# A change to a kernel

A Trainium2 kernel in raw Bass. Each change is traced through the code before it is run; then its result is given, and at the end why.

## The inputs

The reference program's inputs, by name, type and shape:

~~~text
L0_attn_x: float32 [32, 256, 128]
L0_attn_qn_w: float32 [128]
L0_attn_qn_b: float32 [128]
L0_attn_q_w: float32 [128, 128]
L0_attn_q_b: float32 [128]
L0_attn_kvn_w: float32 [128]
L0_attn_kvn_b: float32 [128]
L0_attn_kv_w: float32 [128, 256]
L0_attn_kv_b: float32 [256]
L0_attn_out_w: float32 [128, 128]
L0_attn_out_b: float32 [128]
L0_attn_ln_w: float32 [8]
L0_attn_ln_b: float32 [8]
L0_attn_rh_w: float32 [128, 1]
L0_attn_rh_b: float32 [1]
L0_ffn_routing_token: float32 [128]
L0_ffn_gamma_light: float32 [128]
L0_ffn_w1_light: float32 [128, 64]
L0_ffn_b1_light: float32 [64]
L0_ffn_w2_light: float32 [64, 128]
L0_ffn_b2_light: float32 [128]
L0_ffn_gamma_heavy: float32 [128]
L0_ffn_w1_heavy: float32 [128, 512]
L0_ffn_b1_heavy: float32 [512]
L0_ffn_w2_heavy: float32 [512, 128]
L0_ffn_b2_heavy: float32 [128]
L1_attn_W_qkv: float32 [384, 128]
L1_attn_b_qkv: float32 [384]
L1_ffn_norm_scale: float32 [128]
L1_ffn_gate_w: float32 [32, 128]
L1_ffn_gate_b: float32 [32]
L1_ffn_w1: float32 [32, 256, 128]
L1_ffn_b1: float32 [32, 256]
L1_ffn_w2: float32 [32, 128, 128]
L1_ffn_b2: float32 [32, 128]
~~~

## The kernel

This version passes the check below. Parts that the changes do not touch are left out, as marked.

~~~python
import numpy as np
import concourse.bass as bass
from concourse import mybir
from contextlib import ExitStack
F32 = mybir.dt.float32
BF16 = mybir.dt.bfloat16
I32 = mybir.dt.int32
U32 = mybir.dt.uint32
ALU = mybir.AluOpType
ACT = mybir.ActivationFunctionType
AXX = mybir.AxisListType.X
P = 128
# ... lines 13 to 97 left out
def ffn_stage(nc, core, tag, dram, clear_slots):
# ... lines 99 to 110 left out
    with ExitStack() as ctx:
# ... lines 112 to 136 left out
        cut = sb("route_cut", [NB, SEQ])
# ... lines 138 to 218 left out
        def _(pool):
# ... lines 220 to 222 left out
            pool.sem_inc(hls_used, 2)
# ... lines 224 to 233 left out
        def _(act):
            act.sem_inc(hl_ready, 2)
# ... lines 236 to 271 left out
        def _(dve):
# ... lines 273 to 391 left out
            dve.sem_inc(new_used, 1)
            dve.sem_inc(stats_used, 1)
# ... lines 394 to 416 left out
                last = pe.transpose(bank[4][0:NB, a * P:(a + 1) * P], fac_v[:, :, a], core.ident[:, :])
            last.then_inc(fac_psum, 1)
            pe.wait_ge(slots_ready, 1)
            for n, r in enumerate((slotrow, selrow)):
                for a in range(2):
                    last = pe.transpose(bank[5][:, (2 * n + a) * NB:(2 * n + a + 1) * NB], r[:, a * P:(a + 1) * P],
                                        core.ident[0:NB, 0:NB])
            last.then_inc(slots_psum, 1)
            with pe.Fori(0, NG // 2) as j:
                for u in range(2):
                    g = 2 * j + u
                    pe.wait_ge(pick_ready, g + 1)
                    for half in range(2):
                        pe.wait_ge(xr_ready, 2 * g + NQ + half + 1)
                        for t in range(QT):
                            b, a = 2 * half + t // 2, t % 2
                            last = pe.matmul(bank[0][:, b * P:(b + 1) * P], xr[:, half, t, :],
                                             pick[:, u, 2 * b + a, :], start=(a == 0), stop=(a == 1))
                        last.then_inc(xg_psum, 1)
                    for t in range(GT):
                        last = pe.transpose(bank[1 + t // 4][:, t % 4 * P:(t % 4 + 1) * P], pickw[:, u, t, :],
                                            core.ident[:, :])
                    last.then_inc(pickT_psum, 1)
                    pe.wait_ge(hls_ready, g + 1)
                    for t in range(GT):
                        last = pe.matmul(bank[6 + t // 4][:, t % 4 * P:(t % 4 + 1) * P],
                                         hls[:, u, t * P:(t + 1) * P], w2l[:, :], start=(t % 4 == 0), stop=False,
                                         skip_group_check=True)
                    last.then_inc(hls_used, 1)
                    pe.wait_ge(xg_ready, g + 1)
                    for c in range(HC):
                        if c >= 2:
                            pe.wait_ge(hh_ready, g * HC + c - 1)
                        pe.matmul(bank[4 + c % 2][:, :], w1h[:, c * P:(c + 1) * P], xg[:, :], start=True, stop=True
                                  ).then_inc(hh_psum, 1)
                    pe.wait_ge(hh_ready, g * HC + HC)
                    for b in range(GB):
                        for c in range(HC):
                            last = pe.matmul(bank[3][:, b * P:(b + 1) * P], hh[:, c, b * P:(b + 1) * P],
                                             w2h[:, c, :], start=(c == 0), stop=(c == HC - 1))
                    last.then_inc(y_psum, 1)
                    pe.wait_ge(pickT_ready, 2 * g + 2)
                    pe.wait_ge(y_ready, g + 1)
                    for t in range(GT):
                        last = pe.matmul(bank[6 + t // 4][:, t % 4 * P:(t % 4 + 1) * P], pickT[:, t, :],
                                         y[:, t // 2, :], start=False, stop=True, skip_group_check=True)
                    last.then_inc(out_psum, 1)
def attention_stage(nc, core, tag, dram):
    H, DH = 16, 8
    BT = SEQ // P
    NINE, PARTS = 9, 3
    KR = NINE * DH + PARTS
# ... lines 469 to 475 stand in the diff
    HEAD_EPS = 1e-5
    with ExitStack() as ctx:
        sb = lambda name, shape, dtype=F32: core.sb(f"{tag}_{name}", shape, dtype, ctx)
        sem = lambda name: core.sem(f"{tag}_{name}", ctx)
        bank = core.psum
        B_X, B_PROJ, B_Z, B_MAX, B_ATT, B_PV = 0, 1, 2, (3, 4), (5, 6), 7
        w = sb("w_in", [P, QKR + D])
        w_out = sb("w_out", [P, D])
        norm_w, norm_b = sb("norm_w", [P, 2]), sb("norm_b", [P, 2])
        head_w, head_b = sb("head_w", [P, 1]), sb("head_b", [P, 1])
        rh_b = sb("rh_b", [P, 1])
        bias_in = sb("bias_in_row", [1, QKR + 2 * D])
        brest = sb("bias_rest", [1, QKR + 2 * D])
        bpart = sb("bias_parts", [1, PARTS, QKR + 2 * D], BF16)
        bias = sb("bias_rows", [PARTS, QKR + 2 * D], BF16)
        ones3 = sb("ones3", [PARTS, P], BF16)
        cos, sin = sb("cos", [P, BT, DH]), sb("sin", [P, BT, DH])
        r12, nm12, sfac = sb("ln_ln_scale", [P, NT]), sb("ln_ln_shift", [P, NT]), sb("radius_factor", [P, NT])
        tmp, tmp2 = sb("tmp", [P, NT]), sb("tmp2", [P, NT])
        xn = sb("x_norm", [P, BT, D])
        xT = sb("x_norm_T", [P, BT * P])
        proj = sb("projected", [P, 2, BT, QKR + D])
        by_cos, by_sin = sb("by_cos", [P, BT, 2 * D]), sb("by_sin", [P, BT, 2 * D])
        y = sb("qk_rotated", [P, BT, 2 * D])
        centred, square = sb("centred", [P, BT, 2 * D]), by_cos
        total, total2 = sb("head_total", [P, BT, 2 * H]), sb("head_square_total", [P, BT, 2 * H])
        spread, rstd = sb("head_variance", [P, BT, 2 * H]), sb("head_rstd", [P, BT, 2 * H])
        newton = sb("newton", [P, BT, 2 * H])
        radius, eps_r = sb("radius", [P, BT]), sb("eps_over_radius2", [P, BT])
        z = sb("qk_normed", [P, BT, 2, D])
        zT, zrest = sb("qk_T", [P, 2 * SEQ]), sb("qk_T_rest", [P, 2 * SEQ])
        zpart = sb("qk_parts", [P, 2, PARTS, SEQ], BF16)
        stack_q = [sb(f"q_stack{u}", [KR, H * SEQ], BF16) for u in range(2)]
        stack_k = [sb(f"k_stack{u}", [KR, H * SEQ], BF16) for u in range(2)]
        HH = H // 2
        maxima = sb("maxima", [P, BT, H])
        mpart, mrest = sb("maxima_parts", [HH, 2, PARTS, SEQ], BF16), sb("maxima_rest", [HH, SEQ])
        v1 = sb("v_and_one", [P, 2, BT, H, VC])
        probs = sb("exps", [P, RING, CH * SEQ])
        oT = sb("attended_T", [P, QUAD, SEQ])
        inv = sb("inv_total", [P, BT, H])
        att = sb("attended", [P, BT, D])
        attT = sb("attended_all_T", [P, BT * P])
        bn_raw, bn_new = sb("bn_raw", [P, BT, 6]), sb("bn_new", [P, BT, 2])
        fence, pool_fence, fence_ready = sb("fence", [P, 1]), sb("pool_fence", [P, 2]), sem("fence_ready")
        parts_dram = nc.dram_tensor(f"{tag}_parts", (2, 2, PARTS * P, SEQ), BF16).ap()
        w_loaded, bias_ready, bias_moved, set_up = sem("w_loaded"), sem("bias_ready"), sem("bias_moved"), sem("set_up")
        sqrt_ready, bias_psum, dve_start = sem("sqrt_ready"), sem("bias_psum"), sem("dve_start")
        xn_ready, xT_psum, xT_ready = sem("xn_ready"), sem("xT_psum"), sem("xT_ready")
        proj_psum, proj_ready = sem("proj_psum"), sem("proj_ready")
        cos_done, sin_ready, rope_ready = sem("cos_done"), sem("sin_ready"), sem("rope_ready")
        total_ready, centred_ready, square_ready = sem("total_ready"), sem("centred_ready"), sem("square_ready")
# ... lines 528 to 559 left out
        def _(sp):
# ... lines 561 to 577 left out
            def step(i, u, attend, finish, maxima_, prepare):
# ... lines 579 to 587 left out
                needs = ((parts_stored[1 - u], of_parity(i + 1, 1 - u, 2)), (att_psum, NC * i)) if maxima_ else None
                if attend:
                    maxima_rows(i, u, 1, needs)
                elif maxima_:
                    for s, n in needs:
                        wait(sp, s, n)
                if maxima_:
# ... lines 595 to 607 left out
                if prepare:
# ... lines 609 to 619 left out
        def _(pool):
# ... lines 621 to 623 left out
            def step(i, u, attend, finish, maxima_, prepare):
                if maxima_:
                    wait(pool, pv_done, NC // CH * i)
# ... lines 627 to 632 left out
                if prepare:
# ... lines 634 to 646 left out
        def _(pe):
# ... lines 648 to 654 left out
            def attend_chunk(i, u, c):
                quad, kt, pair = c // 4, c // 2 % 2, c % 2
                wait(pe, exp_ready, NC * i + c - 1)
# ... lines 658 to 663 left out
            def maxima_chunk(i, u, c):
                pair, qt = c // 2, c % 2
                wait(pe, max_ready, NC * (i + 1) + c - 1)
# ... lines 667 to 673 left out
            def pv(i, u, n):
                quad, kt = n // 2, n % 2
                wait(pe, exp_ready, NC * i + 2 * n + 2)
# ... lines 677 to 713 left out
                for quad in range(QUAD):
                    last = pe.transpose(bank[B_Z][:, quad * P:(quad + 1) * P], oT[:, quad, t * P:(t + 1) * P],
                                        core.ident[:, :])
                last.then_inc(o_psum, 1)
            def attended_to_T(b):
                wait(pe, att_ready, BT * (b + 1))
                wait(pe, xT_ready, min(b + 4, NB) if isinstance(b, int) else b + 4)
                for t in range(BT):
                    last = pe.transpose(bank[B_X][:, t * P:(t + 1) * P], att[:, t, :], core.ident[:, :])
                last.then_inc(attT_psum, 1)
            def output(b):
                wait(pe, attT_ready, b + 1)
                wait(pe, proj_ready, BT * (min(b + 4, NB) if isinstance(b, int) else b + 4))
                for t in range(BT):
                    out = bank[B_PROJ][:, t * P:(t + 1) * P]
                    pe.matmul(out, attT[:, t * P:(t + 1) * P], w_out[:, :], start=True, stop=False)
                    last = pe.matmul(out, ones3[:, :], bias[:, QKR + D:], start=False, stop=True)
                last.then_inc(out_psum, 1)
            def maxima_to_T(b, half):
                wait(pe, max_ready, NC * b + NC // 2 * (half + 1))
                if half == 0:
                    wait(pe, attT_ready, b - 1)
                else:
                    wait(pe, mrest_ready, 2 * b + 1)
                for t in range(BT):
                    last = pe.transpose(bank[B_X][0:HH, t * P:(t + 1) * P], maxima[:, t, half * HH:(half + 1) * HH],
                                        core.ident[:, :])
                last.then_inc(max_psum, 1)
            def step(i, u, attend, finish, maxima_, prepare):
                if attend:
                    maxima_to_T(i, 1)
                    wait(pe, v_ready, i + 1)
                for c in range(NC + LAG):
                    if attend and c % (NC // 2) == 0 and c < NC:
                        wait(pe, max_moved[u][c * 2 // NC], of_parity(i, u, PARTS))
                    if attend and c < NC:
                        attend_chunk(i, u, c)
                    if attend and c >= 3 and c % 2 and c // 2 - 1 < NC // 2:
                        pv(i, u, c // 2 - 1)
                    if maxima_ and c >= LAG:
                        if c == LAG:
                            wait(pe, stacked[1 - u], of_parity(i + 1, 1 - u, STACK_DMAS))
                        maxima_chunk(i, 1 - u, c - LAG)
                    if finish and c in (0, 2):
                        o_to_tokens(i - 1, c // 2)
                    if prepare and c == 0:
                        x_to_T(i + 2)
                    if prepare and c in (2, 4):
                        project(i + 2, c // 2 - 1)
                    if finish and c == 4:
                        attended_to_T(i - 1)
                    if finish and c == 6:
# ... lines 766 to 772 stand in the diff
        def _(act):
            act.wait_ge(dve_start, 1)
            act.activation(tmp2[:, :], tmp[:, :], ACT.Sqrt).then_inc(sqrt_ready, 1)
            act.wait_ge(dve_start, 5)
            act.activation(sfac[:, :], tmp[:, :], ACT.Sqrt).then_inc(sqrt_ready, 1)
            act.wait_ge(set_up, 1)
            act.preload_act_table_set("natural_log_exp_and_others")
            def exps(i, u, c):
                wait(act, att_psum, NC * i + c + 1)
                wait(act, pv_done, NC // 2 * i + (c - RING) // 2 + 1)
                act.activation(probs[:, c % RING, :], bank[B_ATT[c % 2]], ACT.Exp, scale=float(1.0 / np.sqrt(DH))
                               ).then_inc(exp_ready, 1)
            def projected(b, u, t):
                wait(act, proj_psum, BT * b + t + 1)
                wait(act, v_ready, b - 1)
                act.activation(proj[:, u, t, :], bank[B_PROJ][:, 0:QKR + D], ACT.Copy).then_inc(proj_ready, 1)
            def attended(i, half):
                wait(act, pv_done, NC // 2 * i + NC // 4 * (half + 1))
                wait(act, o_psum, BT * i)
                act.activation(oT[:, 2 * half:2 * half + 2, :], bank[B_PV], ACT.Copy).then_inc(oT_ready, 1)
            def negated1(b, v, half):
                wait(act, max_psum, 2 * b + half + 1)
                wait(act, max_moved[1 - v][half], of_parity(b - 1, 1 - v, PARTS))
                act.activation(mpart[:, half, 0, :], bank[B_X][0:HH, 0:SEQ], ACT.Copy, scale=-1.0
                               ).then_inc(mpart1_ready, 1)
            def negated2(b, half):
                wait(act, mrest_ready, 2 * b + half + 1)
                act.activation(mpart[:, half, 1, :], mrest[:, :], ACT.Copy).then_inc(mpart2_ready, 1)
            def step(i, u, attend, finish, maxima_, prepare):
                b = i + 2
                if attend:
                    negated1(i, u, 1)
                for c in range(NC):
                    if attend:
# ... lines 807 to 816 stand in the diff
                    if prepare and c in (2, 4):
                        projected(b, u, c // 2 - 1)
                    if finish and c == 4:
                        wait(act, attT_psum, i)
                        act.activation(attT[:, :], bank[B_X][:, 0:BT * P], ACT.Copy).then_inc(attT_ready, 1)
                    if prepare and c == 9:
                        wait(act, centred_ready, b + 1)
                        wait(act, rope_ready, b + 1)
                        act.activation(square[:, :, :], centred[:, :, :], ACT.Square).then_inc(square_ready, 1)
                    if prepare and c == 12:
                        wait(act, spread_ready, b + 1)
                        act.activation(newton[:, :, :], spread[:, :, :], ACT.Ln).then_inc(ln_done, 1)
                        wait(act, ln_done, b + 1)
                        act.activation(rstd[:, :, :], newton[:, :, :], ACT.Exp, scale=-0.5).then_inc(rstd_ready, 1)
                    if attend and c == 10:
                        attended(i, 0)
                    if prepare and c == 15:
                        wait(act, z_psum, b + 1)
                        act.activation(zT[:, :], bank[B_Z], ACT.Identity, scale=head_w[:, :], bias=head_b[:, :]
                                       ).then_inc(zT_ready, 1)
                        wait(act, zT_ready, b + 1)
                        wait(act, parts_stored[1 - u], of_parity(b - 1, 1 - u, 2))
                        act.activation(zpart[:, :, 0, :], zT[:, :].rearrange("p (s t) -> p s t", s=2), ACT.Copy
                                       ).then_inc(part1_ready, 1)
                    if prepare and c == 15:
                        wait(act, rest_ready, b + 1)
                        act.activation(zpart[:, :, 1, :], zrest[:, :].rearrange("p (s t) -> p s t", s=2), ACT.Copy
# ... lines 844 to 849 stand in the diff
            var, mean = core.stats[:, :, 1], core.stats[:, :, 0]
            c0 = Chain(dve, dve_start)
            c0.link(dve.tensor_scalar(tmp[:, :], var, LN_EPS, None, ALU.add))
            dve.wait_ge(sqrt_ready, 1)
            c0.link(dve.reciprocal(r12[:, :], tmp2[:, :]))
            c0.link(dve.tensor_tensor(tmp2[:, :], r12[:, :], var, ALU.mult))
            c0.link(dve.tensor_tensor(tmp[:, :], r12[:, :], tmp2[:, :], ALU.mult))
            c0.link(dve.tensor_scalar(tmp[:, :], tmp[:, :], LN_EPS, None, ALU.add))
            dve.wait_ge(sqrt_ready, 2)
            c0.link(dve.reciprocal(tmp[:, :], sfac[:, :]))
            c0.link(dve.tensor_tensor(r12[:, :], r12[:, :], tmp[:, :], ALU.mult))
            c0.link(dve.scalar_tensor_tensor(nm12[:, :], mean, -1.0, r12[:, :], ALU.mult, ALU.mult))
            dve.wait_ge(w_loaded, 16 * W_LOADS)
            c0.link(dve.memset(bias_in[:, 2 * D:QKR], 0.0))
            dve.wait_ge(bias_psum, 1)
            for cols in (slice(0, 2 * D), slice(QKR, QKR + D)):
                last = dve.tensor_tensor(bias_in[:, cols], bias_in[:, cols], bank[0][0:1, cols], ALU.add)
            c0.link(last)
            for part in range(PARTS):
                left = bias_in if part == 0 else brest
                c0.link(dve.tensor_copy(bpart[:, part, :], left[:, :]))
                if part < 2:
                    c0.link(dve.tensor_tensor(brest[:, :], left[:, :], bpart[:, part, :], ALU.subtract))
            dve.sem_inc(bias_ready, 1)
            dve.tensor_scalar(w[:, 0:D], w[:, 0:D], norm_w[:, 0:1], None, ALU.mult)
            for cols in (slice(D, 2 * D), slice(QKR, QKR + D)):
                dve.tensor_scalar(w[:, cols], w[:, cols], norm_w[:, 1:2], None, ALU.mult)
            dve.memset(ones3[:, :], 1.0)
            for u in range(2):
                dve.memset(stack_q[u][:, :], 1.0)
                dve.memset(stack_k[u][:, :], 1.0)
                dve.memset(v1[:, u, :, :, :], 0.0)
            c0.link(dve.memset(fence[:, :], 0.0))
            for u in range(2):
                last = dve.memset(v1[:, u, :, :, DH:DH + 1], 1.0)
            c0.link(last)
            dve.sem_inc(set_up, 1)
            prep, fin = Chain(dve, dve_chain), Chain(dve, dve_end)
            heads = lambda a: a.rearrange("p t (h d) -> p t h d", d=DH)
            flat_heads = lambda a: a[:, :, :].rearrange("p t (h d) -> p (t h) d", d=DH)
            small = lambda a: a[:, :, :].rearrange("p t h -> p (t h)")
            per_head = lambda a: small(a).unsqueeze(2).broadcast_to([P, BT * 2 * H, DH])
            PREP_LINKS, FIN_LINKS = 10, 3
            def scale(b):
                wait(dve, xT_psum, b)
                for t in range(BT):
                    last = dve.tensor_scalar(xn[:, t, :], core.x[:, bass.ds(b * BT + t, 1), :],
                                             r12[:, bass.ds(b * BT + t, 1)], nm12[:, bass.ds(b * BT + t, 1)],
                                             ALU.mult, ALU.add)
                last.then_inc(xn_ready, 1)
            def divide(b, t):
                wait(dve, o_psum, BT * b + t + 1)
                o = bank[B_Z].rearrange("p (h c) -> p h c", c=VC)
# ... lines 903 to 907 left out
            def add_output(b):
                fin.count = b * FIN_LINKS
                wait(dve, out_psum, b + 1)
                xb = core.x[:, bass.ds(b * BT, BT), :]
                dve.tensor_tensor(xb, xb, bank[B_PROJ][:, 0:BT * P].rearrange("p (t d) -> p t d", d=D), ALU.add
                                  ).then_inc(x_ready, 1)
                wait(dve, x_ready, b + 1)
                dve.memset(fence[:, :], 0.0)
                for t in range(BT):
                    last = dve.bn_stats(bn_raw[:, t, :], core.x[:, bass.ds(b * BT + t, 1), :])
                fin.link(last)
                dve.memset(fence[:, :], 0.0)
                for t in range(BT):
                    last = dve.bn_aggr(bn_new[:, t, :], bn_raw[:, t, :])
                fin.link(last)
                fin.link(dve.tensor_scalar(core.stats[:, bass.ds(b * BT, BT), :], bn_new[:, :, :], 0.0, None, ALU.add))
            def rotate(b, u):
                wait(dve, proj_ready, BT * (b + 1))
                wait(dve, rope_ready, b)
                src, dst = heads(proj[:, u, :, 0:2 * D]), heads(by_sin[:, :, :])
                table = lambda a: a.unsqueeze(2).broadcast_to([P, BT, 2 * H, DH // 2])
                dve.tensor_tensor(dst[:, :, :, 0::2], src[:, :, :, 1::2], table(sin[:, :, 0::2]), ALU.mult)
                dve.tensor_tensor(dst[:, :, :, 1::2], src[:, :, :, 0::2], table(sin[:, :, 1::2]), ALU.mult
                                  ).then_inc(sin_ready, 1)
                prep.count = b * PREP_LINKS
                wait(dve, spread_ready, b)
                prep.link(dve.tensor_tensor(radius[:, :], proj[:, u, :, 2 * D], sfac[:, bass.ds(b * BT, BT)], ALU.mult))
                prep.link(dve.tensor_scalar(radius[:, :], radius[:, :], rh_b[:, :], 1.0 / 100.0, ALU.add, ALU.mult))
                prep.link(dve.tensor_scalar(radius[:, :], radius[:, :], 0.5, 2.0, ALU.max, ALU.min))
                prep.link(dve.scalar_tensor_tensor(eps_r[:, :], radius[:, :], 1.0 / HEAD_EPS, radius[:, :], ALU.mult,
                                                   ALU.mult))
                prep.link(dve.reciprocal(eps_r[:, :], eps_r[:, :]))
            def centre(b):
                wait(dve, rope_ready, b + 1)
                wait(dve, centred_ready, b)
                wait(dve, z_ready, b)
                prep.link(dve.tensor_reduce(small(total), flat_heads(y), AXX, ALU.add))
                dve.scalar_tensor_tensor(flat_heads(centred), per_head(total), -1.0 / DH, flat_heads(y), ALU.mult, ALU.add
                                         ).then_inc(centred_ready, 1)
            def variance(b):
                wait(dve, square_ready, b + 1)
                prep.link(dve.tensor_reduce(small(total2), flat_heads(square), AXX, ALU.add))
                for t in range(BT):
                    last = dve.tensor_scalar(spread[:, t, :], total2[:, t, :], 1.0 / DH, eps_r[:, t:t + 1], ALU.mult,
                                             ALU.add)
                last.then_inc(spread_ready, 1)
            def normalise(b):
                wait(dve, rstd_ready, b + 1)
                prep.link(dve.tensor_tensor(newton[:, :, :], spread[:, :, :], rstd[:, :, :], ALU.mult))
                prep.link(dve.scalar_tensor_tensor(newton[:, :, :], newton[:, :, :], -0.5, rstd[:, :, :], ALU.mult,
                                                   ALU.mult))
                prep.link(dve.scalar_tensor_tensor(rstd[:, :, :], newton[:, :, :], 1.5, rstd[:, :, :], ALU.add, ALU.mult))
                wait(dve, z_psum, b)
                for t in range(BT):
                    for side in range(2):
                        cols = slice(side * D, (side + 1) * D)
                        last = dve.tensor_tensor(
                            z[:, t, side, :].rearrange("p (d h) -> p h d", h=H),
                            centred[:, t, cols].rearrange("p (h d) -> p h d", d=DH),
                            rstd[:, t, side * H:(side + 1) * H].unsqueeze(2).broadcast_to([P, H, DH]), ALU.mult)
                last.then_inc(z_ready, 1)
            def maxima_chunk(i, c):
                pair, qt = c // 2, c % 2
                wait(dve, s_psum, NC * (i + 1) + c + 1)
                wait(dve, max_psum, 2 * i + 1 + c * 2 // NC)
                dve.tensor_reduce(maxima[:, qt, CH * pair:CH * (pair + 1)],
                                  bank[B_MAX[c % 2]].rearrange("p (h k) -> p h k", h=CH), AXX, ALU.max
                                  ).then_inc(max_ready, 1)
            two = lambda a: a[:, :].rearrange("p (s t) -> p s t", s=2)
            def negated1(b, half):
                wait(dve, mpart1_ready, 2 * b + half + 1)
                wait(dve, mpart3_ready, 2 * b + half)
                dve.scalar_tensor_tensor(mrest[:, :], bank[B_X][0:HH, 0:SEQ], -1.0, mpart[:, half, 0, :], ALU.mult,
                                         ALU.subtract).then_inc(mrest_ready, 1)
            def negated2(b, half):
                wait(dve, mpart2_ready, 2 * b + half + 1)
                dve.tensor_tensor(mpart[:, half, 2, :], mrest[:, :], mpart[:, half, 1, :], ALU.subtract
                                  ).then_inc(mpart3_ready, 1)
            def step(i, u, attend, finish, maxima_, prepare):
                b = i + 2
                if attend:
                    negated1(i, 1)
                    negated2(i, 1)
# ... lines 991 to 1014 stand in the diff
                if prepare:
                    wait(dve, part2_ready, b + 1)
                    dve.tensor_tensor(zpart[:, :, 2, :], two(zrest), zpart[:, :, 1, :], ALU.subtract
                                      ).then_inc(part3_ready, 1)
                if not isinstance(i, int) or i + 3 < NB:
                    scale(b + 1)
            scale(0)
            run(dve, step)
def moe_stage(nc, core, tag, dram):
    E, TOPK, FF = 32, 4, P
    LIMIT, ALPHA, EPS = 7.0, 1.702, 1e-5
    NQ = 4
    TQ = NT // NQ
    ST = QUARTER_SLOT_TILES
    GS = 4
    NS = NQ * ST // GS
    NTG = NT // GS
    IPG = GS * TOPK
    NE = NT * E
    ROUND = float(2 ** 23)
    with ExitStack() as ctx:
        sb = lambda name, shape, dtype=F32, c=None: core.sb(f"{tag}_{name}", shape, dtype, c or ctx)
        sem = lambda name: core.sem(f"{tag}_{name}", ctx)
        bank, flat = core.psum, core.all_psum
        w1 = sb("w1", [P, E * 2 * FF])
        w2 = sb("w2", [P, E * D])
        gate_w = sb("gate_w", [P, E])
        gate_b = sb("gate_b", [P, GS, E])
        nscale = sb("norm_scale", [P, 1])
        b1 = sb("b1_rows", [3, E * 2 * FF], BF16)
        b2 = sb("b2_rows", [3, E * D], BF16)
        ones3 = sb("ones3", [3, P], BF16)
        xs_all = sb("x_scaled", [P, NT, D])
        pos = sb("pos", [P, NT, TOPK], I32)
        weight = sb("weight", [P, NT, TOPK])
        keep = sb("keep_scale", [P, NT])
        kshift = sb("keep_shift", [P, NT])
        tile_expert = sb("tile_expert", [1, NQ * ST], I32)
        w_loaded, b_loaded = sem("w_loaded"), sem("b_loaded")
        w_ready, b_ready, b_moved = sem("w_ready"), sem("b_ready"), sem("b_moved")
        dve_done, sqrt_ready, scales_ready = sem("dve_done"), sem("sqrt_ready"), sem("scales_ready")
        xr_ready, xr_kept = sem("xr_ready"), sem("xr_kept")
        xT_psum, xT_ready, gate_psum = sem("xT_psum"), sem("xT_ready"), sem("gate_psum")
        logits_used = sem("logits_used")
        top_ready, exp_ready, member_ready = sem("top_ready"), sem("exp_ready"), sem("member_ready")
        rank_psum, route_ready, expert_psum = sem("rank_psum"), sem("route_ready"), sem("expert_psum")
        expert_row, expert_moved = sem("expert_row"), sem("expert_moved")
        B1_COLS, B2_COLS = E * 2 * FF // P, E * D // P
        with ExitStack() as c2:
            sb2 = lambda name, shape, dtype=F32: sb(name, shape, dtype, c2)
            rs, nm = sb2("rms_scale", [P, NT]), sb2("rms_shift", [P, NT])
            tmp, tmp2, r1 = sb2("tmp", [P, NT]), sb2("tmp2", [P, NT]), sb2("ln_scale", [P, NT])
# ... lines 1067 to 1161 left out
            def _(dve):
# ... lines 1163 to 1187 left out
                dve.sem_inc(b_ready, 1)
# ... lines 1189 to 1197 left out
                dve.sem_inc(logits_used, 2)
# ... lines 1199 to 1375 left out
        def _(pe):
            pe.sem_inc(xsT_psum, 2)
# ... lines 1378 to 1439 left out
        def _(act):
            act.preload_act_table(ACT.Silu)
            act.sem_inc(y_ready, 2)
# ... lines 1443 to 1481 left out
        def _(dve):
            c = Chain(dve, dve_chain)
            dve.sem_inc(hw_ready, 1)
            dve.sem_inc(lin_ready, 2)
            dve.sem_inc(combined, 2)
# ... lines 1487 to 1542 left out
def retention_stage(nc, core, tag, dram):
# ... lines 1544 to 1546 left out
    BT = SEQ // P
    with ExitStack() as ctx:
# ... lines 1549 to 1576 left out
        sum_psum, prod_done, out_done = sem("sum_psum"), sem("prod_done"), sem("out_done")
# ... lines 1578 to 1580 left out
            sp.dma_start(braw[:, :], dram["b_qkv"].rearrange("(p n) -> p n", p=P)).then_inc(b_loaded, 16)
            sp.dma_start(w[:, :], dram["W_qkv_t"]).then_inc(w_loaded, 16)
            sp.dma_start(upto[:, :], dram["upto"]).then_inc(w_loaded, 16)
            sp.dma_start(cos[:, :, :], dram["cos"]).then_inc(w_loaded, 16)
            sp.dma_start(sin[:, :, :], dram["sin"]).then_inc(w_loaded, 16)
            sp.wait_ge(b_ready, 1)
            for part in range(3):
                sp.dma_start(bias[part:part + 1, :], bpart[:, part, :]).then_inc(b_moved, 16)
            sp.wait_ge(b_moved, 48)
        W_LOADS = 4
        @block.vector
        def _(dve):
            var, mean = core.stats[:, :, 1], core.stats[:, :, 0]
            c = Chain(dve, dve_done)
            c.link(dve.tensor_scalar(tmp[:, :], var, LN_EPS, None, ALU.add))
            dve.wait_ge(sqrt_ready, 1)
            c.link(dve.reciprocal(r1[:, :], tmp2[:, :]))
            c.link(dve.scalar_tensor_tensor(nm[:, :], mean, -1.0, r1[:, :], ALU.mult, ALU.mult))
            dve.memset(ones3[:, :], 1.0)
            dve.memset(ones[:, :], 1.0)
            dve.wait_ge(b_loaded, 16)
            for part in range(3):
                left = braw if part == 0 else brest
                c.link(dve.tensor_copy(bpart[:, part, :], left[:, :]))
                if part < 2:
                    c.link(dve.tensor_tensor(brest[:, :], left[:, :], bpart[:, part, :], ALU.subtract))
            dve.sem_inc(b_ready, 1)
            dve.wait_ge(w_loaded, 16 * W_LOADS)
            c.link(dve.memset(fence[:, :], 0.0))
            before, PER_BATCH = c.count, 6
            def scale(b, u):
                if not (isinstance(b, int) and b < 2):
                    dve.wait_ge(xT_psum, b - 1)
                for t in range(BT):
                    last = dve.tensor_scalar(xn[:, u, t, :], core.x[:, bass.ds(b * BT + t, 1), :],
                                             r1[:, bass.ds(b * BT + t, 1)], nm[:, bass.ds(b * BT + t, 1)],
                                             ALU.mult, ALU.add)
                last.then_inc(xn_ready, 1)
            def rotated_half(b, u):
                dve.wait_ge(qkv_ready, b + 2)
                dve.wait_ge(rope_ready, b + 1)
                heads = lambda a: a.rearrange("p t (h d) -> p t h d", d=DH)
                table = lambda a: a.unsqueeze(2).broadcast_to([P, BT, 2 * H, HALF])
                src, dst = heads(qkv[:, u, :, 0:2 * D]), heads(by_sin[:, :, :])
                dve.tensor_tensor(dst[:, :, :, 0:HALF], src[:, :, :, HALF:], table(sin[:, :, 0:HALF]), ALU.mult)
                dve.tensor_tensor(dst[:, :, :, HALF:], src[:, :, :, 0:HALF], table(sin[:, :, HALF:]), ALU.mult
                                  ).then_inc(sin_ready, 1)
            def finish(b, u):
                c.count = before + b * PER_BATCH
                for t in range(BT):
                    dve.wait_ge(sum_psum, BT * b + t + 1)
                    sums = flat[:, (4 + 2 * t) * 512:(6 + 2 * t) * 512].rearrange("p (h e d) -> p h e d", h=H, e=DH)
                    q = qk[:, u, t, 0:D].rearrange("p (h d) -> p h d", d=DH).unsqueeze(2).broadcast_to([P, H, DH, DH])
# ... lines 1634 to 1640 stand in the diff
                c.link(dve.tensor_tensor(core.x[:, bass.ds(b * BT, BT), :], core.x[:, bass.ds(b * BT, BT), :],
                                         acc[:, :, :], ALU.add))
                dve.memset(fence[:, :], 0.0)
                for t in range(BT):
                    last = dve.bn_stats(bn_raw[:, t, :], core.x[:, bass.ds(b * BT + t, 1), :])
                c.link(last)
                dve.memset(fence[:, :], 0.0)
                for t in range(BT):
                    last = dve.bn_aggr(bn_new[:, t, :], bn_raw[:, t, :])
                c.link(last)
# ... lines 1651 to 1657 stand in the diff
            scale(1, 1)
            rotated_half(0, 0)
            with dve.Fori(0, NB // 2 - 1) as j:
                for u in range(2):
                    rotated_half(2 * j + u + 1, 1 - u)
                    scale(2 * j + u + 2, u)
                    finish(2 * j + u, u)
            rotated_half(NB - 1, 1)
            finish(NB - 2, 0)
            finish(NB - 1, 1)
        @block.gpsimd
        def _(pool):
            pool.wait_ge(set_up, 1)
            pool.wait_ge(w_loaded, 16 * W_LOADS)
            heads = lambda a: a.rearrange("p t (h d) -> p t h d", d=DH)
            with pool.Fori(0, NB // 2) as j:
                for u in range(2):
                    b = 2 * j + u
                    pool.wait_ge(qkv_ready, b + 2)
                    pool.tensor_tensor(heads(by_cos[:, :, :]), heads(qkv[:, u, :, 0:2 * D]),
                                       cos[:, :, :].unsqueeze(2).broadcast_to([P, BT, 2 * H, DH]), ALU.mult
# ... lines 1679 to 1685 stand in the diff
                        k = qk[:, u, t, D:2 * D].rearrange("p (h d) -> p h d", d=DH).unsqueeze(2)
                        v = qkv[:, u, t, 2 * D:].rearrange("p (h e) -> p h e", e=DH).unsqueeze(3)
                        last = pool.tensor_tensor(kv[:, u, t, :].rearrange("p (h e d) -> p h e d", h=H, e=DH),
                                                  k.broadcast_to([P, H, DH, DH]), v.broadcast_to([P, H, DH, DH]),
                                                  ALU.mult)
                    last.then_inc(kv_ready, 1)
        @block.scalar
        def _(act):
            act.wait_ge(dve_done, 1)
            act.activation(tmp2[:, :], tmp[:, :], ACT.Sqrt).then_inc(sqrt_ready, 1)
            act.preload_act_table(ACT.Copy)
            with act.Fori(0, NB // 2) as j:
                for u in range(2):
                    b = 2 * j + u
                    act.wait_ge(xT_psum, b + 1)
                    act.activation(xT[:, u, :], bank[u][:, 0:BT * P], ACT.Copy).then_inc(xT_ready, 1)
                    act.wait_ge(qkv_psum, b + 1)
                    act.wait_ge(kv_ready, b + 1)
                    for t in range(BT):
                        last = act.activation(qkv[:, u, t, :], bank[2 + t][:, 0:3 * D], ACT.Copy)
                    last.then_inc(qkv_ready, 1)
        @block.tensor
        def _(pe):
            pe.wait_ge(b_moved, 48)
            pe.wait_ge(set_up, 1)
            def project(b, u):
                pe.wait_ge(xn_ready, b + 1)
                for t in range(BT):
                    last = pe.transpose(bank[u][:, t * P:(t + 1) * P], xn[:, u, t, :], core.ident[:, :])
                last.then_inc(xT_psum, 1)
                pe.wait_ge(xT_ready, b + 1)
                pe.wait_ge(qkv_ready, b + 1)
                for t in range(BT):
                    pe.matmul(bank[2 + t][:, 0:3 * D], xT[:, u, t * P:(t + 1) * P], w[:, :], start=True, stop=False)
                    last = pe.matmul(bank[2 + t][:, 0:3 * D], ones3[:, :], bias[:, :], start=False, stop=True)
                last.then_inc(qkv_psum, 1)
# ... lines 1722 to 1728 stand in the diff
                            pe.matmul(bank[4 + 2 * t + h], ones[:, :], kv[:, u, s, cols], start=(s == 0), stop=False)
                        last = pe.matmul(bank[4 + 2 * t + h], upto[:, :], kv[:, u, t, cols], start=(t == 0), stop=True)
                    last.then_inc(sum_psum, 1)
            project(0, 0)
            with pe.Fori(0, NB // 2 - 1) as j:
                for v in range(2):
                    project(2 * j + 1 + v, 1 - v)
                    running_sums(2 * j + v, v)
            project(NB - 1, 1)
            running_sums(NB - 2, 0)
            running_sums(NB - 1, 1)
def store_stage(nc, core, out_dram):
    with ExitStack() as ctx:
        stored = core.sem("stored", ctx)
        block = ctx.enter_context(nc.Block())
        CH = 8
        @block.sync
        def _(sp):
            for c in range(NT // CH):
                sp.dma_start(out_dram[c * CH * P:(c + 1) * CH * P, :].rearrange("(n p) d -> p n d", p=P),
                             core.x[:, c * CH:(c + 1) * CH, :]).then_inc(stored, 16)
            sp.wait_ge(stored, 16 * (NT // CH))
            sp.wait_ge(core.slots_zeroed, 16 * SLOT_CHUNKS)
def build(nc, ins, out, stages):
    f = {k: v for k, v in ins.items()}
    x_dram = f["L0_attn_x"].rearrange("b n d -> (b n) d")
    out_dram = out.rearrange("b n d -> (b n) d")
    ffn = {k[len("L0_ffn_"):]: v for k, v in f.items() if k.startswith("L0_ffn_")}
    moe = {k[len("L1_ffn_"):]: v for k, v in f.items() if k.startswith("L1_ffn_")}
    moe["before"], moe["partition_no"] = f["before"], f["partition_no"]
    att = {k[len("L0_attn_"):]: v for k, v in f.items() if k.startswith("L0_attn_")}
    att["pair_cos"], att["pair_sin"] = f["pair_cos"], f["pair_sin"]
    ret = {k: f[k] for k in ("cos", "sin", "upto")}
    ret["W_qkv_t"], ret["b_qkv"] = f["L1_attn_W_qkv_t"], f["L1_attn_b_qkv"]
    with ExitStack() as ctx:
        core = Core(nc, ctx)
        load_stage(nc, core, x_dram, f, clear_slots=(1 not in stages))
        core.end_stage()
        if 1 in stages:
            ffn_stage(nc, core, "ffn_a", ffn, clear_slots=True)
            core.end_stage()
        if 2 in stages:
            attention_stage(nc, core, "att", att)
            core.end_stage()
        if 3 in stages:
            ffn_stage(nc, core, "ffn_b", ffn, clear_slots=False)
            core.end_stage()
        if 4 in stages:
            moe_stage(nc, core, "moe_a", moe)
            core.end_stage()
        if 5 in stages:
            retention_stage(nc, core, "ret", ret)
# ... lines 1781 to 1827 left out
~~~

## The check

Each version is built for the chip and then run in the instruction-level simulator with its race detector on. The run must end, and the outputs must be finite and agree with the reference within bounds. A version can fail by a data race, a semaphore race, a deadlock, NaN or inf, wrong values, a read of memory that it has not written, or a refusal by the build. The simulator fills memory that was never written with NaN and refuses most reads of bytes that still belong to an earlier tile.

## Change 1, to the kernel above

~~~diff
--- before.py
+++ after.py
@@ -469,7 +469,7 @@
     CH = 2
     NC = H * BT // CH
     RING = 8
-    LAG = 4
+    LAG = 8
     QUAD = 4
     VC = 32
     QKR = 2 * D + 1
@@ -766,7 +766,7 @@
                         output(i - 1)
                     if prepare and c == 15:
                         z_to_T(i + 2)
-                    if maxima_ and c == 13:
+                    if maxima_ and c == LAG + NC // 2:
                         maxima_to_T(i + 1, 0)
             run(pe, step)
         @block.scalar
@@ -807,10 +807,6 @@
                         exps(i, u, c)
                     if attend and c == 0:
                         negated2(i, 1)
-                    if maxima_ and c == 13:
-                        negated1(i + 1, 1 - u, 0)
-                    if maxima_ and c == 14:
-                        negated2(i + 1, 0)
                     if prepare and c == 0:
                         wait(act, xT_psum, b + 1)
                         act.activation(xT[:, :], bank[B_X][:, 0:BT * P], ACT.Copy).then_inc(xT_ready, 1)
@@ -844,6 +840,9 @@
                                        ).then_inc(part2_ready, 1)
                 if attend:
                     attended(i, 1)
+                if maxima_:
+                    negated1(i + 1, 1 - u, 0)
+                    negated2(i + 1, 0)
             run(act, step)
         @block.vector
         def _(dve):
@@ -991,24 +990,24 @@
                 if finish:
                     for t in range(BT):
                         divide(i - 1, t)
+                if prepare:
+                    rotate(b, u)
+                if finish:
+                    add_output(i - 1)
                 for c in range(NC):
                     if maxima_:
                         maxima_chunk(i, c)
                     if prepare and c == 0:
-                        rotate(b, u)
-                    if finish and c == 2:
-                        add_output(i - 1)
-                    if prepare and c == 4:
                         centre(b)
-                    if prepare and c == 7:
+                    if prepare and c == 3:
                         variance(b)
-                    if prepare and c == 10:
+                    if prepare and c == 6:
                         normalise(b)
-                    if maxima_ and c == 11:
+                    if maxima_ and c == 10:
                         negated1(i + 1, 0)
                     if maxima_ and c == 12:
                         negated2(i + 1, 0)
-                    if prepare and c == 13:
+                    if prepare and c == 11:
                         wait(dve, part1_ready, b + 1)
                         wait(dve, part3_ready, b)
                         dve.tensor_tensor(two(zrest), two(zT), zpart[:, :, 0, :], ALU.subtract).then_inc(rest_ready, 1)
@@ -1634,7 +1633,7 @@
                     dve.tensor_tensor(prod[:, t, :].rearrange("p (h e d) -> p h e d", h=H, e=DH), sums, q, ALU.mult
                                       ).then_inc(prod_done, 1)
                 for t in range(BT):
-                    dve.wait_ge(prod_done, BT * b + t + 1 + BT)
+                    dve.wait_ge(prod_done, BT * b + t + 2 + BT)
                     last = dve.tensor_reduce(acc[:, t, :], prod[:, t, :].rearrange("p (n d) -> p n d", d=DH), AXX,
                                              ALU.add)
                     c.link(last)
@@ -1651,7 +1650,7 @@
                 c.link(dve.tensor_scalar(core.stats[:, bass.ds(b * BT, BT), :], bn_new[:, :, :], 0.0, None, ALU.add))
             dve.sem_inc(rope_ready, 1)
             dve.sem_inc(qkv_ready, 1)
-            dve.sem_inc(prod_done, BT)
+            dve.sem_inc(prod_done, BT + 1)
             dve.sem_inc(kv_ready, 2)
             dve.sem_inc(set_up, 1)
             scale(0, 0)
@@ -1679,7 +1678,7 @@
                                        ).then_inc(cos_done, 1)
                     pool.wait_ge(cos_done, b + 1)
                     pool.wait_ge(sin_ready, b + 1)
-                    pool.wait_ge(prod_done, BT * b)
+                    pool.wait_ge(prod_done, BT * b + 1)
                     pool.tensor_tensor(qk[:, u, :, :], by_cos[:, :, :], by_sin[:, :, :], ALU.add).then_inc(rope_ready, 1)
                     pool.wait_ge(rope_ready, b + 2)
                     for t in range(BT):
@@ -1722,7 +1721,7 @@
             def running_sums(b, u):
                 pe.wait_ge(kv_ready, b + 3)
                 for t in range(BT):
-                    pe.wait_ge(prod_done, BT * b + t + 1)
+                    pe.wait_ge(prod_done, BT * b + t + 2)
                     for h in range(KV // 512):
                         cols = slice(h * 512, (h + 1) * 512)
                         for s in range(t):
~~~

### Trace

1. The hunks, in diff order.
 - `LAG` goes from 4 to 8. It sets the PE loop length and the start of `maxima_chunk`.
 - PE: `maxima_to_T(i + 1, 0)` moves from c 13 to `LAG + NC // 2` (B_X, `max_psum`).
 - ACT: `negated1(i + 1, 1 - u, 0)` and `negated2(i + 1, 0)` leave c 13 and c 14 (`mpart`, `mpart1_ready`, `mpart2_ready`).
 - ACT: the same two calls go after the loop, behind `attended(i, 1)`.
 - DVE: `rotate` and `add_output` go ahead of the loop. `centre` moves 4→0, `variance` 7→3, `normalise` 10→6, `negated1` 11→10, and the `zrest` block 13→11. `negated2` stays at 12.
 - Retention: the `prod_done` seed becomes BT + 1, and three waits on it rise by one (DVE, Pool, PE).

2. Constants. A `B_ATT` bank feeds CH*SEQ = 2*SEQ fp32 columns, and a bank holds 512, so SEQ = 256 fits and gives BT = 2. NC = 16*2/2 = 16. The PE loop now has 24 trips instead of 20, and `LAG + NC // 2` = 16.

3. Does PE at c = 16 ask for something it has yet to issue? `maxima_chunk(i, 1 - u, c - LAG)` runs chunks 0 to 7 at c = 8 to 15, and chunk 8 at c = 16 ahead of the transpose. `maxima_to_T(i + 1, 0)` waits `max_ready` ≥ 16(i+1)+8, which DVE reaches after chunks 0 to 7. Those are issued already. Chunk 15 is issued at c = 23, the last trip, so all sixteen are covered. PE closes on its own count.

4. Does hoisting `rotate` and `add_output` starve DVE before its first `maxima_chunk`? `rotate` waits `proj_ready` ≥ 2(b+1), supplied by ACT `projected` at c 2 and 4, after PE `project` at c 2 and 4. `add_output(i - 1)` waits `out_psum` ≥ i, from PE `output(i - 1)` at c = 6. That follows `attended_to_T` at c = 4 and ACT's `attT` copy at c = 4; `divide` on DVE comes first. PE starts maxima chunks only at c = 8, so it does not need DVE's maxima results before c = 6. No loop appears here in the printed lines.

5. The earlier norm chain. `centre` at c 0 gives `centred_ready` to ACT at c = 9. ACT's `square_ready` frees `variance` at DVE c = 3, and `spread_ready` frees ACT c = 12. `rstd_ready` frees `normalise` at DVE c = 6. DVE chunks 0 to 6 need PE c = 8 to 14, which ACT's `exps` up to c = 12 and beyond can feed. `z_ready` then exists, and `z_to_T(i + 2)` at PE c = 15 gives `z_psum` (its wait is among the lines left out). So ACT can reach its c = 15 blocks.

6. The moved ACT negation. The suspicion: does anything ACT must pass before the loop's end need DVE to be beyond c = 10? DVE at c = 10 calls `negated1(i + 1, 0)`, whose first line is `wait(dve, mpart1_ready, 2 * b + half + 1)`, here 2(i+1)+1. Increments of `mpart1_ready` come from ACT's `negated1`; the one that reaches this value is now after the whole c loop.
 Inside that loop, at c = 15 with `prepare`, ACT first writes `zpart[:, :, 0, :]` and raises `part1_ready`. It then executes `wait(act, rest_ready, b + 1)` before making `zpart[:, :, 1, :]`.
 The printed producer of `rest_ready` is DVE's `zrest` subtraction, now at c = 11, behind the c = 10 call in DVE's program order.

7. Numbers for a middle step, i = 3, b = 5. Before it, `rest_ready` = 5 for batches 0 to 4, and `mpart1_ready` = 8 after ACT's `negated1(3, ., 1)` at the start of the step. DVE finishes `maxima_chunk(3, 10)` and waits for `mpart1_ready` ≥ 9. ACT reaches c = 15 and waits for `rest_ready` ≥ 6. ACT would make the ninth count only after that wait; DVE would make the sixth only after its own. Each engine's waits stand in its in-order instruction stream, and the Trainium skill's PSUM page gives the ScalarE and VectorE queues as strict FIFO. Neither side can step past.

8. Could the two flags never be true together? `attended_to_T(i - 1)` waits `xT_ready` at b+4 = i+3, the count after preparing batch i+2 in the same step. So the steady step prepares i+2 while finishing i-1, and it takes maxima for i+1 in between. The first joint step should be i = -1: DVE waits for `mpart1_ready` ≥ 1 while ACT waits for `rest_ready` ≥ 2, with 1 made for batch 0. The body of `run` is left out, but the index pattern needs this overlap.
 In the old order ACT's negation was at c = 13, ahead of the c = 15 wait, and DVE's `zrest` block at 13 stood behind a wait that ACT c = 13 could satisfy. The move reverses that relation.

9. Could a seed open the cycle? A seed on `rest_ready` would let ACT read `zrest` ahead of its write, and one on `mpart1_ready` would let DVE read an unwritten `mpart`. The printed start of DVE has neither. No printed line breaks the cycle.

10. Retention counts. With the seed at 3, PE waits 2b+t+2: for b = 0 these are 2 and 3, both met by the seed, as 1 and 2 were met by 2. DVE `finish` waits 2b+t+4, which is the seed plus 2b plus t+1 products: 4 and 5 for b = 0, exact. Pool waits 2b+1, which for b = 2 is 5 = 3 + 2, so batch 0's products are done before `qk` slot 0 is rewritten. The last batch shifts by the same one. This hunk is neutral.

11. Weighing. The retention shift, the PE lag and the hoisted DVE work hold. The crossed waits of step 6 involve no timing: on every schedule DVE stops at `mpart1_ready` and ACT at `rest_ready`, the first time `prepare` and `maxima_` meet. PE then runs dry, and the attention stage cannot end. The forecast is a deadlock.

Verdict before the run: it deadlocks (chance of passing: 3 in 100).

### Result

The version deadlocked.

~~~text
DeadlockException: Deadlock detected!
simulate(): machine quiescent with 28 timeline(s) still parked — deadlock:
  core 0 I-1887: parked on SemWait { wait: SyncWait { sync_type: semaphore, id: 192, ant_name: Some("att_mpart3_ready"), wait_mode: sem_ge_imm, wait_value: Some(1), wait_reg: None }, receive_overhead_ns: 0 }
  core 0 I-2115: parked on SemWait { wait: SyncWait { sync_type: semaphore, id: 161, ant_name: Some("att_proj_ready"), wait_mode: sem_ge_imm, wait_value: Some(6), wait_reg: None }, receive_overhead_ns: 8 }
  core 0 I-2295: parked on SemWait { wait: SyncWait { sync_type: semaphore, id: 187, ant_name: Some("att_max_ready"), wait_mode: sem_ge_imm, wait_value: Some(12), wait_reg: None }, receive_overhead_ns: 29 }
  core 0 I-3934: parked on SemWait { wait: SyncWait { sync_type: semaphore, id: 177, ant_name: Some("att_rest_ready"), wait_mode: sem_ge_imm, wait_value: Some(2), wait_reg: None }, receive_overhead_ns: 8 }
[cut]
~~~

## Trying a fix

Step 6 found the crossing and step 8 its first step: ACT is parked on `att_rest_ready` at 2; `att_max_ready` at 12 is PE's chunk 13, as DVE stopped after chunk 10. The `mpart1_ready` line is cut. The repair must put DVE's `zrest` block ahead of `negated1(i + 1, 0)`.

~~~diff
--- before.py
+++ after.py
@@ -1004,5 +1004,5 @@
                     if prepare and c == 6:
                         normalise(b)
-                    if maxima_ and c == 10:
+                    if maxima_ and c == 12:
                         negated1(i + 1, 0)
                     if maxima_ and c == 12:
~~~

DVE now raises `rest_ready` at c 11, so ACT can leave c 15, run `attended(i, 1)` and make `mpart1_ready`. At c 12 DVE runs `negated1` and then `negated2`, matching ACT's order after its loop. `attended(i, 1)` needs `pv(i, u, 7)` at PE c 17 and `negated1` on ACT needs the transpose at 16; neither needs DVE chunk 12. The risk is a left-out wait on SP, Pool or PE, which seems small. Chance of passing: 88 in 100.

The patched version passed the check.

The run confirms that with `negated1` at c 12, behind the `zrest` block, the check passes; it was not run on a chip. The patch cures the fault. It gives up the change's earlier `negated1`, now two chunks later and one later than before the change. The "must put" written before the run is too strong: an ACT `negated1` ahead of its `rest_ready` wait would also break the cycle. That left-out waits bring no trouble was a guess.

## Why change 1 failed

The deciding rule is in the code: two waits on in-order engines can never be met when the increment for each stands behind the other. The PSUM page calls the ScalarE and VectorE queues strict FIFO, so a chip would likely hang too; not run. Before the change ACT's `negated1` at c 13 stood ahead of its c = 15 wait, so DVE's park at c 11 was always released.

The trace in hindsight. The forecast was right, and by the real cause. Steps 6 and 8 decided it, and both hold. Step 2 guessed SEQ = 256, which is not printed. Step 8 inferred the flags from the index pattern, as the body of `run` is left out; step 5 rested on the unseen `z_to_T`. The result settles the joint step. The numbers of step 7 (9 and 6) recount correctly, but the run never reaches i = 3. Step 4's hoisting and step 10's retention shift also stand in the patched version, which passed as a whole; neither was tested alone.

To carry over. When a call that raises a semaphore is moved later in an engine's stream, list every wait that the engine now passes before it. Check that no increment which those waits need, directly or through another engine, stands behind a wait for the moved call's own increment. Where flags select the calls, start with the first step in which they are on together.
